# First feed-forward pass, its SBUF budget: routing scratch tiles, the zero fill of the expert slots, and the call sequence of the macaron block

A Trainium2 kernel in raw Bass, reviewed for correctness before it was run.

## The reference

~~~python
import numpy as np
import jax
import jax.numpy as jnp
def _softmax(x, axis=-1):
    return jax.nn.softmax(x, axis=axis)
def _gelu(x):
    return jax.nn.gelu(x, approximate=True)
def _silu(x):
    return jax.nn.silu(x)
def _sigmoid(x):
    return jax.nn.sigmoid(x)
def _layernorm(x, axis=-1, eps=1e-05):
    m = jnp.mean(x, axis=axis, keepdims=True)
    v = jnp.var(x, axis=axis, keepdims=True)
    return (x - m) / jnp.sqrt(v + eps)
def _scatter_add(tgt, idx, src, axis=0):
    return tgt.at[idx].add(src)
def _segment_sum(src, seg, n):
    return jax.ops.segment_sum(src, seg, n)
kernel_name = 'mk_macaron_d1_jaxref_r8_2fffa6'
def setup_inputs(seed: int=0):
    np.random.seed(seed)
    _w = jnp.asarray
    def _L0_attn_setup():
        import jax, jax.numpy as jnp
        import numpy as np
        H = 32
        KV = 8
        D = 128
        WINDOW = 128
        THETA = 10000.0
        def _rope_tables(seq_len, dtype=jnp.float32):
            inv_freq = 1.0 / THETA ** (jnp.arange(0, D, 2, dtype=jnp.float32) / D)
            t = jnp.arange(seq_len, dtype=jnp.float32)
            freqs = t[:, None] * inv_freq[None, :]
            emb = jnp.concatenate([freqs, freqs], axis=-1)
            return (jnp.cos(emb).astype(dtype), jnp.sin(emb).astype(dtype))
        def _rotate_half(x):
            x1, x2 = (x[..., :D // 2], x[..., D // 2:])
            return jnp.concatenate([-x2, x1], axis=-1)
        key = jax.random.key(seed)
        ks = jax.random.split(key, 5)
        B, S, E = (1, 256, 512)
        sc = 0.02
        return {'hidden_states': jax.random.normal(ks[0], (B, S, E), jnp.float32), 'Wq': jax.random.normal(ks[1], (H * D, E), jnp.float32) * sc, 'Wk': jax.random.normal(ks[2], (KV * D, E), jnp.float32) * sc, 'Wv': jax.random.normal(ks[3], (KV * D, E), jnp.float32) * sc, 'Wo': jax.random.normal(ks[4], (E, H * D), jnp.float32) * sc}
    _L0_attn_in = _L0_attn_setup()
    def _L0_ffn_setup():
        import jax, jax.numpy as jnp
        import numpy as np
        DIM = 512
        INTER = 128
        E = 16
        GROUPS = 4
        LIM = 2
        K = 2
        SHARED_INTER = 2 * INTER
        SCALE = 1.0
        key = jax.random.key(seed)
        ks = jax.random.split(key, 16)
        def n(k, shape, s=0.02):
            return jax.random.normal(k, shape, jnp.float32) * s
        return {'x': jax.random.normal(ks[0], (1, 256, DIM), jnp.float32), 'router_w': n(ks[1], (DIM, E)), 'router_b': n(ks[2], (E,)), 'router_bias': n(ks[3], (E,), 1.0), 'ew1': n(ks[4], (E, DIM, INTER)), 'eb1': n(ks[5], (E, INTER)), 'ew2': n(ks[6], (E, DIM, INTER)), 'eb2': n(ks[7], (E, INTER)), 'ew3': n(ks[8], (E, INTER, DIM)), 'eb3': n(ks[9], (E, DIM)), 'sw1': n(ks[10], (DIM, SHARED_INTER)), 'sb1': n(ks[11], (SHARED_INTER,)), 'sw2': n(ks[12], (DIM, SHARED_INTER)), 'sb2': n(ks[13], (SHARED_INTER,)), 'sw3': n(ks[14], (SHARED_INTER, DIM)), 'sb3': n(ks[15], (DIM,))}
    _L0_ffn_in = _L0_ffn_setup()
    _d = {'L0_attn_hidden_states': _L0_attn_in['hidden_states'], 'L0_attn_Wq': _L0_attn_in['Wq'], 'L0_attn_Wk': _L0_attn_in['Wk'], 'L0_attn_Wv': _L0_attn_in['Wv'], 'L0_attn_Wo': _L0_attn_in['Wo'], 'L0_ffn_router_w': _L0_ffn_in['router_w'], 'L0_ffn_router_b': _L0_ffn_in['router_b'], 'L0_ffn_router_bias': _L0_ffn_in['router_bias'], 'L0_ffn_ew1': _L0_ffn_in['ew1'], 'L0_ffn_eb1': _L0_ffn_in['eb1'], 'L0_ffn_ew2': _L0_ffn_in['ew2'], 'L0_ffn_eb2': _L0_ffn_in['eb2'], 'L0_ffn_ew3': _L0_ffn_in['ew3'], 'L0_ffn_eb3': _L0_ffn_in['eb3'], 'L0_ffn_sw1': _L0_ffn_in['sw1'], 'L0_ffn_sb1': _L0_ffn_in['sb1'], 'L0_ffn_sw2': _L0_ffn_in['sw2'], 'L0_ffn_sb2': _L0_ffn_in['sb2'], 'L0_ffn_sw3': _L0_ffn_in['sw3'], 'L0_ffn_sb3': _L0_ffn_in['sb3']}
    _x0 = _d['L0_attn_hidden_states']
    _d['L0_attn_hidden_states'] = jax.random.normal(jax.random.fold_in(jax.random.key(seed), 1), (8, 256, 512), dtype=_x0.dtype)
    del _x0
    return _d
def reference(L0_attn_hidden_states, L0_attn_Wq, L0_attn_Wk, L0_attn_Wv, L0_attn_Wo, L0_ffn_router_w, L0_ffn_router_b, L0_ffn_router_bias, L0_ffn_ew1, L0_ffn_eb1, L0_ffn_ew2, L0_ffn_eb2, L0_ffn_ew3, L0_ffn_eb3, L0_ffn_sw1, L0_ffn_sb1, L0_ffn_sw2, L0_ffn_sb2, L0_ffn_sw3, L0_ffn_sb3):
    def _L0_attn_ref(hidden_states, Wq, Wk, Wv, Wo):
        import jax, jax.numpy as jnp
        import numpy as np
        H = 32
        KV = 8
        D = 128
        WINDOW = 128
        THETA = 10000.0
        def _rope_tables(seq_len, dtype=jnp.float32):
            inv_freq = 1.0 / THETA ** (jnp.arange(0, D, 2, dtype=jnp.float32) / D)
            t = jnp.arange(seq_len, dtype=jnp.float32)
            freqs = t[:, None] * inv_freq[None, :]
            emb = jnp.concatenate([freqs, freqs], axis=-1)
            return (jnp.cos(emb).astype(dtype), jnp.sin(emb).astype(dtype))
        def _rotate_half(x):
            x1, x2 = (x[..., :D // 2], x[..., D // 2:])
            return jnp.concatenate([-x2, x1], axis=-1)
        B, S, E = hidden_states.shape
        q = (hidden_states @ Wq.T).reshape(B, S, H, D).transpose(0, 2, 1, 3)
        k = (hidden_states @ Wk.T).reshape(B, S, KV, D).transpose(0, 2, 1, 3)
        v = (hidden_states @ Wv.T).reshape(B, S, KV, D).transpose(0, 2, 1, 3)
        cos, sin = _rope_tables(S, hidden_states.dtype)
        cos = cos[None, None]
        sin = sin[None, None]
        q = q * cos + _rotate_half(q) * sin
        k = k * cos + _rotate_half(k) * sin
        k = jnp.repeat(k, H // KV, axis=1)
        v = jnp.repeat(v, H // KV, axis=1)
        scores = jnp.einsum('bhqd,bhkd->bhqk', q, k) / jnp.sqrt(jnp.asarray(D, q.dtype))
        i = jnp.arange(S)[:, None]
        j = jnp.arange(S)[None, :]
        band = jnp.abs(i - j) < WINDOW
        scores = jnp.where(band[None, None], -jnp.inf, scores)
        attn = jax.nn.softmax(scores, axis=-1)
        out = jnp.einsum('bhqk,bhkd->bhqd', attn, v)
        out = out.transpose(0, 2, 1, 3).reshape(B, S, H * D)
        return out @ Wo.T
    def _L0_ffn_ref(x, router_w, router_b, router_bias, ew1, eb1, ew2, eb2, ew3, eb3, sw1, sb1, sw2, sb2, sw3, sb3):
        import jax, jax.numpy as jnp
        import numpy as np
        DIM = 512
        INTER = 128
        E = 16
        GROUPS = 4
        LIM = 2
        K = 2
        SHARED_INTER = 2 * INTER
        SCALE = 1.0
        shape = x.shape
        xt = x.reshape(-1, DIM)
        T = xt.shape[0]
        logits = xt @ router_w + router_b
        scores = jax.nn.softmax(logits.astype(jnp.float32), axis=-1) + router_bias
        g = scores.reshape(T, GROUPS, E // GROUPS)
        _, gidx = jax.lax.top_k(g.max(axis=-1), LIM)
        keep = jnp.zeros((T, GROUPS), bool).at[jnp.arange(T)[:, None], gidx].set(True)
        masked = jnp.where(keep[:, :, None], g, -jnp.inf).reshape(T, E)
        _, idx = jax.lax.top_k(masked, K)
        vals = (jnp.take_along_axis(scores, idx, axis=1) * SCALE).astype(x.dtype)
        gate = jnp.zeros((T, E), x.dtype).at[jnp.arange(T)[:, None], idx].add(vals)
        def step(y, p):
            w1, b1, w2, b2, w3, b3, ge = p
            h = jax.nn.silu(xt @ w1 + b1) * (xt @ w2 + b2)
            return (y + ge[:, None] * (h @ w3 + b3), None)
        y, _ = jax.lax.scan(step, jnp.zeros_like(xt), (ew1, eb1, ew2, eb2, ew3, eb3, gate.T))
        z = jax.nn.silu(xt @ sw1 + sb1) * (xt @ sw2 + sb2) @ sw3 + sb3
        return (y + z).reshape(shape)
    x = L0_attn_hidden_states
    x = x + 0.5 * _L0_ffn_ref(_layernorm(x, axis=-1), L0_ffn_router_w, L0_ffn_router_b, L0_ffn_router_bias, L0_ffn_ew1, L0_ffn_eb1, L0_ffn_ew2, L0_ffn_eb2, L0_ffn_ew3, L0_ffn_eb3, L0_ffn_sw1, L0_ffn_sb1, L0_ffn_sw2, L0_ffn_sb2, L0_ffn_sw3, L0_ffn_sb3)
    x = x + _L0_attn_ref(_layernorm(x, axis=-1), L0_attn_Wq, L0_attn_Wk, L0_attn_Wv, L0_attn_Wo)
    x = x + 0.5 * _L0_ffn_ref(_layernorm(x, axis=-1), L0_ffn_router_w, L0_ffn_router_b, L0_ffn_router_bias, L0_ffn_ew1, L0_ffn_eb1, L0_ffn_ew2, L0_ffn_eb2, L0_ffn_ew3, L0_ffn_eb3, L0_ffn_sw1, L0_ffn_sb1, L0_ffn_sw2, L0_ffn_sb2, L0_ffn_sw3, L0_ffn_sb3)
    return x
_drawn_inputs = setup_inputs
def setup_inputs(seed=0):
    import zlib
    import numpy as np
    out = dict(_drawn_inputs(seed))
    spreads = {}
    factors = {'L0_ffn_router_w': 8.0,
     'L0_ffn_router_b': 192.708,
     'L0_ffn_eb1': 8.0,
     'L0_ffn_eb2': 8.0,
     'L0_ffn_sb1': 33.822,
     'L0_ffn_sb2': 32.89,
     'L0_ffn_sb3': 2.787}
    for name, (base, spread) in spreads.items():
        noise = np.random.default_rng([zlib.crc32(name.encode()), seed]).standard_normal(out[name].shape)
        drawn = base * np.exp(spread * noise) if base else spread * noise
        out[name] = jnp.asarray(drawn.astype(out[name].dtype))
    for name, factor in factors.items():
        out[name] = (out[name] * factor).astype(out[name].dtype)
    return out
~~~

## The kernel before

This version read memory that it had not written, or went out of bounds:

~~~text
RuntimeError: Attempt to read data for sbuf tensor X (id: 6) accessed memory that's uninitialized
~~~

Parts that the change does not touch are left out, as marked.

~~~python
from contextlib import ExitStack
import concourse.bass as bass
from concourse import mybir
F32 = mybir.dt.float32
F32R = mybir.dt.float32r
ACT = mybir.ActivationFunctionType
ALU = mybir.AluOpType
AX_X = mybir.AxisListType.X
P = 128
BATCH, SEQ, DIM = 8, 256, 512
TOKENS = BATCH * SEQ
TILES = TOKENS // P
KT = DIM // P
CHUNK = 512
CHUNKS = TOKENS // CHUNK
CT = CHUNK // P
EXPERTS, INTER, GROUPS_R = 16, 128, 4
SLICES = EXPERTS + 2
W_UP, W_DOWN = KT * INTER, DIM
W_SLICE = 2 * W_UP + W_DOWN
RAW_SLICE = W_SLICE + 2
HEADS, KV, HD = 32, 8, 128
QPK = HEADS // KV
W_QKV = (QPK + 2) * DIM
W_O = QPK * DIM
EPS = 1e-5
RING = 4
SLOT_TILES = -(-(2 * TILES + EXPERTS - 1) // RING) * RING
TRI_AT = 3 * P + 2 * SEQ
BIG = 1e30
PARTS = ((0, 0), (0, 1), (1, 0))
def bc(ap, shape):
    return ap.unsqueeze(len(shape) - 1).to_broadcast(list(shape))
class Semaphores:
    def __init__(self, nc, ctx, tag):
        self.nc, self.ctx, self.tag, self.all = nc, ctx, tag, []
    def __call__(self, name):
        self.all.append(self.ctx.enter_context(self.nc.semaphore(name + self.tag)))
# ... lines 39 to 49 left out
def normalise(nc, ctx, sem, tag, X, XT, ident, work, moments, start, router_w=None, logits=None,
              router_in=None, x_in=None, ident_in=None, zeros=None):
    mean_var, rstd = moments
    xn, rows = work
    split = len(XT) == 2
    stats = ctx.enter_context(nc.sbuf_tensor(f"stats{tag}", [P, TILES, 6], F32))
    std = ctx.enter_context(nc.sbuf_tensor(f"std{tag}", [P, TILES], F32))
    eps = ctx.enter_context(nc.sbuf_tensor(f"eps{tag}", [P, 1], F32))
# ... lines 58 to 61 left out
    with ExitStack() as inner:
        bank = [inner.enter_context(nc.psum_tensor(f"turn{i}{tag}", [P, KT, P], F32)) for i in range(CT)]
        if router_w is not None:
            logit_rows = [inner.enter_context(nc.psum_tensor(f"logit_rows{i}{tag}", [P, CHUNK], F32)) for i in range(2)]
# ... lines 66 to 69 left out
        def _(dve):
            dve.memset(eps[:], EPS).then_inc(eps_set, 1)
            for t in range(TILES):
                if x_in is not None and t % CT == 0:
                    dve.wait_ge(x_in[t // CT], 16)
                dve.bn_stats(stats[:, t, :], X[:, t, :]).then_inc(stats_done, 1)
# ... lines 76 to 87 left out
            def four_tiles(c):
                for b in range(CT):
# ... lines 90 to 92 left out
                    dve.tensor_scalar(xn[:, b, :], X[:, t, :], mean_var[:, t, 0:1], rstd[:, bass.ds(t, 1)],
                                      ALU.subtract, ALU.mult).then_inc(xn_ready, 1)
                if split and not is_first(c):
                    low_parts(c - 1)
            each(dve, CHUNKS, four_tiles)
            if split:
                low_parts(CHUNKS - 1)
        if zeros is not None:
            @block.gpsimd
            def _(pool):
                pool.memset(zeros[0][:], 0.0).then_inc(zeros[1], 1)
        @block.scalar
        def _(act):
            act.wait_ge(eps_set, 1)
            act.wait_ge(aggr_done, TILES)
            act.activation(std[:], mean_var[:, :, 1], ACT.Sqrt, bias=eps[:, 0:1]).then_inc(std_done, 1)
            def copy_rows(c, half):
                act.wait_ge(rows_done, c + 1)
                act.activation(rows[0:EXPERTS, bass.ds(c * CHUNK, CHUNK)], logit_rows[half][0:EXPERTS, :], ACT.Copy).then_inc(rows_copied, 1)
            def four_tiles(c):
                for b in range(CT):
# ... lines 114 to 116 left out
            for c in range(CHUNKS):
                four_tiles(c)
                if router_w is not None and c:
                    copy_rows(c - 1, (c - 1) % 2)
            if router_w is not None:
                copy_rows(CHUNKS - 1, 1)
        if start:
            block.sync(start)
        @block.tensor
        def _(pe):
            def route(c, half):
                pe.wait_ge(high_ready, (c + 1) * CT)
                if c >= 2:
                    pe.wait_ge(rows_copied, c - 1)
                for k in range(KT):
                    last = pe.matmul(logit_rows[half][0:EXPERTS, :], router_w[:, k, :], XT[0][:, k, c * CHUNK:(c + 1) * CHUNK],
                                     start=(k == 0), stop=(k == KT - 1))
                last.then_inc(rows_done, 1)
            def four_tiles(c):
                for b in range(CT):
                    t = c * CT + b
                    pe.wait_ge(xn_ready, t + 1)
                    if not is_first(c):
                        pe.wait_ge(low_ready if split else high_ready, t - CT + 1)
                    for k in range(KT):
                        last = pe.transpose(bank[b][:, k, :], xn[:, b, k * P:(k + 1) * P], ident[:])
                    last.then_inc(turned, 1)
            if ident_in is not None:
                pe.wait_ge(ident_in, 16)
            if router_w is None:
                each(pe, CHUNKS, four_tiles)
            else:
                for c in range(CHUNKS):
                    four_tiles(c)
# ... lines 151 to 159 left out
def shared_expert(nc, ctx, inner, sem, tag, first_chunk, X, XT, picks, ident, weights):
    w, b, b3, w_in = weights
    def bank(name):
        return inner.enter_context(nc.psum_tensor(name + tag, [P, CHUNK], F32))
    up1, up2, y = [bank(f"up1_{j}_{first_chunk}") for j in range(2)], bank(f"up2_{first_chunk}"), [bank(f"y{t}_{first_chunk}") for t in range(CT)]
    gates, silu, prod = (ctx.enter_context(nc.sbuf_tensor(f"{x}_{first_chunk}{tag}", [P, 2, CHUNK], F32)) for x in ("gates", "silu", "prod"))
# ... lines 166 to 203 left out
    def products(pool, i):
        for j in range(2):
            s = 2 * i + j
            pool.wait_ge(silu_done, s + 1)
            pool.wait_ge(lin_done, s + 1)
            pool.tensor_tensor(prod[:, j, :], silu[:, j, :], prod[:, j, :], ALU.mult).then_inc(prod_done, 1)
    def down(pe, i):
        if i:
            pe.wait_ge(y_added, i * CT)
        pe.wait_ge(gates_copied, i + 1)
        for t in range(CT):
            pe.matmul(y[t][:], gates[0:EXPERTS + 1, i, t * P:(t + 1) * P], b3[0:EXPERTS + 1, :], start=True, stop=False)
            for j in range(2):
                pe.wait_ge(prod_done, 2 * i + j + 1)
                last = pe.matmul(y[t][:], prod[:, j, t * P:(t + 1) * P], w[:, j, 2 * W_UP:W_SLICE], start=False, stop=(j == 1))
            last.then_inc(y_done, 1)
    def add(dve, i):
        for t in range(CT):
            at = (first_chunk + i) * CT + t
            dve.wait_ge(y_done, i * CT + t + 1)
            dve.scalar_tensor_tensor(X[:, at, :], y[t][:], 0.5, X[:, at, :], ALU.mult, ALU.add).then_inc(y_added, 1)
    return up, turn_gates, copy_gates, hidden, products, down, add, y_added
def route_and_share(nc, ctx, sem, pool_sem, tag, X, XT, moments, logits, rows, tri, tile_index, ident, weights, routed, picks, xslots, filled):
    mean_var, rstd = moments
    pos, half_gate, tile_expert = routed
    n = TILES * EXPERTS
    G3 = (P, TILES, GROUPS_R)
    E3 = (P, TILES, EXPERTS)
    three = "p (t e) -> p t e"
    def sb(name, shape, dt=F32):
        return ctx.enter_context(nc.sbuf_tensor(name + tag, shape, dt))
    lg, ex, sc, eq, cand, one2 = (sb(x, [P, TILES, EXPERTS]) for x in ("lg", "ex", "sc", "eq", "cand", "one2"))
    ms, one = ex, [lg, one2]
    chosen = sb("chosen", [P, TILES + 1, EXPERTS])
    gmax, geq, gcand, keep1, keep2, gleft, pen = (
        sb(x, [P, TILES, GROUPS_R]) for x in ("gmax", "geq", "gcand", "keep1", "keep2", "gleft", "pen"))
    m, total, inv, m1, low = (sb(x, [P, TILES]) for x in ("m", "total", "inv", "m1", "low"))
    count, whole, tiles_e, upto, base = (sb(x, [P, EXPERTS]) for x in ("count", "whole", "tiles_e", "upto", "base"))
    whole_i = sb("whole_i", [P, EXPERTS], mybir.dt.int32)
    ones_row = sb("ones_row", [P, P])
    owner = sb("owner", [P, SLOT_TILES])
    xn = sb("xn", [P, RING, DIM])
    before = xn[:].rearrange("p r d -> p (r d)")[:, 0:SLOT_TILES * EXPERTS].rearrange("p (s e) -> p s e", e=EXPERTS)
    step, shifted, exped, chosen_ready, ones_set, counted = (
        sem("step"), sem("shifted"), sem("exped"), sem("chosen_ready"), sem("ones_set"), sem("counted"))
    gates_ready = sem("gates_ready")
    routed_ready, xn_ready = sem("routed_ready"), sem("xn_again")
    sent = [pool_sem(f"sent{i}_") for i in range(RING)]
    with ExitStack() as inner:
        up, turn_gates, copy_gates, shared_hidden, products, down, add, _ = shared_expert(
            nc, ctx, inner, sem, tag, 0, X, XT, picks, ident, weights)
        block = inner.enter_context(nc.Block())
        @block.vector
        def _(dve):
            done = [0]
            def link(ins):
                done[0] += 1
                ins.then_inc(step, 1)
                dve.wait_ge(step, done[0])
            def first_max(values, marks, equal, candidate, idx, shape):
                link(dve.tensor_reduce(m1[:], values, AX_X, ALU.max))
                link(dve.tensor_tensor(equal, values, bc(m1[:], shape), ALU.is_equal))
                link(dve.tensor_tensor(candidate, equal, idx, ALU.mult))
                link(dve.tensor_reduce(low[:], candidate, AX_X, ALU.min))
                link(dve.tensor_tensor(marks, candidate, bc(low[:], shape), ALU.is_equal))
            idx_e = rows[:, 2, 0:EXPERTS].unsqueeze(1).to_broadcast(list(E3))
            idx_g = rows[:, 2, 0:GROUPS_R].unsqueeze(1).to_broadcast(list(G3))
            dve.memset(ones_row[:], 1.0).then_inc(ones_set, 1)
            dve.memset(chosen[:, TILES, :], 0.0).then_inc(ones_set, 1)
            link(dve.tensor_tensor(lg[:], logits[:, 0:n].rearrange(three, t=TILES), rows[:, 0, :].unsqueeze(1).to_broadcast(list(E3)), ALU.add))
            link(dve.tensor_reduce(m[:], lg[:], AX_X, ALU.max))
            dve.tensor_tensor(lg[:], lg[:], bc(m[:], E3), ALU.subtract).then_inc(shifted, 1)
            dve.wait_ge(exped, 1)
            link(dve.tensor_reduce(total[:], ex[:], AX_X, ALU.add))
            link(dve.reciprocal(inv[:], total[:]))
            link(dve.tensor_tensor(sc[:], ex[:], bc(inv[:], E3), ALU.mult))
            link(dve.tensor_tensor(sc[:], sc[:], rows[:, 1, :].unsqueeze(1).to_broadcast(list(E3)), ALU.add))
            by_group = "p t (g e) -> p t g e"
            link(dve.tensor_reduce(gmax[:], sc[:].rearrange(by_group, g=GROUPS_R), AX_X, ALU.max))
            first_max(gmax[:], keep1[:], geq[:], gcand[:], idx_g, G3)
            link(dve.scalar_tensor_tensor(gleft[:], keep1[:], -2 * BIG, gmax[:], ALU.mult, ALU.add))
            first_max(gleft[:], keep2[:], geq[:], gcand[:], idx_g, G3)
            link(dve.tensor_tensor(keep1[:], keep1[:], keep2[:], ALU.add))
            link(dve.tensor_scalar(pen[:], keep1[:], -1.0, BIG, ALU.add, ALU.mult))
            link(dve.tensor_tensor(ms[:].rearrange(by_group, g=GROUPS_R), sc[:].rearrange(by_group, g=GROUPS_R),
                                   bc(pen[:], (P, TILES, GROUPS_R, EXPERTS // GROUPS_R)), ALU.add))
            first_max(ms[:], one[0][:], eq[:], cand[:], idx_e, E3)
            link(dve.scalar_tensor_tensor(ms[:], one[0][:], -2 * BIG, ms[:], ALU.mult, ALU.add))
            first_max(ms[:], one[1][:], eq[:], cand[:], idx_e, E3)
            dve.tensor_tensor(chosen[:, 0:TILES, :], one[0][:], one[1][:], ALU.add).then_inc(chosen_ready, 1)
            dve.wait_ge(chosen_ready, 1)
            dve.tensor_tensor(picks[:], sc[:], chosen[:, 0:TILES, :], ALU.mult).then_inc(gates_ready, 1)
            for k in range(2):
                link(dve.tensor_tensor(cand[:], sc[:], one[k][:], ALU.mult))
                link(dve.tensor_reduce(total[:], cand[:], AX_X, ALU.add))
                link(dve.tensor_scalar(half_gate[:, k, :], total[:], 0.5, None, ALU.mult))
            dve.wait_ge(counted, 1)
            link(dve.tensor_scalar(whole[:], logits[:, n:n + EXPERTS], 1.0 / P, (P - 1.0) / P - 0.5 + 0.5 / P, ALU.mult, ALU.add))
            link(dve.tensor_copy(whole_i[:], whole[:]))
            link(dve.tensor_copy(tiles_e[:], whole_i[:]))
            link(dve.tensor_tensor_scan(upto[:], ones_row[:, 0:EXPERTS], tiles_e[:], 0.0, ALU.mult, ALU.add))
            link(dve.tensor_tensor(base[:], upto[:], tiles_e[:], ALU.subtract))
            link(dve.tensor_scalar(base[:], base[:], float(P), None, ALU.mult))
            link(dve.tensor_tensor(ms[:], logits[:, 0:n].rearrange(three, t=TILES), base[:].unsqueeze(1).to_broadcast(list(E3)), ALU.add))
            for k in range(2):
                link(dve.tensor_tensor(cand[:], ms[:], one[k][:], ALU.mult))
                link(dve.tensor_reduce(total[:], cand[:], AX_X, ALU.add))
                dve.tensor_copy(pos[:, k, :], total[:]).then_inc(routed_ready, 1)
            link(dve.tensor_tensor(before, upto[:].unsqueeze(1).to_broadcast([P, SLOT_TILES, EXPERTS]),
                                   bc(tile_index[:], (P, SLOT_TILES, EXPERTS)), ALU.is_le))
            link(dve.tensor_reduce(owner[:], before, AX_X, ALU.add))
            dve.tensor_scalar(tile_expert[:], owner[:], EXPERTS - 1.0, None, ALU.min).then_inc(routed_ready, 1)
            copy_gates(dve, 0, logits)
            copy_gates(dve, 1, logits)
            def rows_again(c):
                for t in range(c * CT, (c + 1) * CT):
                    if t >= RING:
                        dve.wait_ge(sent[t % RING], 32 * (t // RING))
                    dve.tensor_scalar(xn[:, t % RING, :], X[:, t, :], mean_var[:, t, 0:1], rstd[:, t:t + 1],
                                      ALU.subtract, ALU.mult).then_inc(xn_ready, 1)
                dve.wait_ge(xn_ready, (c + 1) * CT)
            rows_again(0)
            rows_again(1)
            add(dve, 0)
            rows_again(2)
            add(dve, 1)
            rows_again(3)
        @block.gpsimd
        def _(pool):
            def send(c):
                for t in range(c * CT, (c + 1) * CT):
                    pool.wait_ge(routed_ready, 2)
                    pool.wait_ge(xn_ready, t + 1)
                    for k in range(2):
                        pool.indirect_dma_start(xslots, bass.IndirectOffsetOnAxis(ap=pos[:, k, t:t + 1], axis=0),
                                                xn[:, t % RING, :], None).then_inc(sent[t % RING], 16)
            products(pool, 0)
            pool.wait_ge(filled, 16)
            send(0)
            send(1)
            products(pool, 1)
            send(2)
            send(3)
            for i in range(RING):
                pool.wait_ge(sent[i], 32 * (TILES // RING))
        @block.scalar
        def _(act):
            act.wait_ge(shifted, 1)
            act.activation(ex[:], lg[:], ACT.Exp).then_inc(exped, 1)
            shared_hidden(act, 0)
            shared_hidden(act, 1)
        @block.tensor
        def _(pe):
# ... lines 357 to 359 left out
            pe.wait_ge(chosen_ready, 1)
            pe.matmul(logits[:, 0:n + EXPERTS], tri[:], chosen[:].rearrange("p t e -> p (t e)"), start=True, stop=False)
            for t in range(TILES):
                last = pe.matmul(logits[:, (t + 1) * EXPERTS:n + EXPERTS].rearrange(three, e=EXPERTS), ones_row[:],
                                 chosen[:, t, :].unsqueeze(1).to_broadcast([P, TILES - t, EXPERTS]),
                                 start=False, stop=(t == TILES - 1))
            last.then_inc(counted, 1)
            pe.wait_ge(gates_ready, 1)
# ... lines 368 to 374 left out
def run_experts(nc, ctx, sem, pool_sem, tag, ident, W, w_in, b12, b12_in, b12_dram, tile_expert, xslots, yslots):
    def sb(name, shape, dt=F32):
        return ctx.enter_context(nc.sbuf_tensor(name + tag, shape, dt))
# ... lines 378 to 383 left out
    with ExitStack() as inner:
        def bank(name, width):
            return [inner.enter_context(nc.psum_tensor(f"{name}{i}{tag}", [P, CHUNK], F32))[:, 0:width] for i in range(2)]
# ... lines 387 to 389 left out
        def rounds(eng, step):
            def body(i):
                for r in range(RING):
                    step(i * RING + r, r)
            each(eng, SLOT_TILES // RING, body)
        @block.sync
        def _(sp):
            def step(j, r):
                if not (isinstance(j, int) and j < RING):
                    sp.wait_ge(turned, j - RING + 1)
                sp.dma_start(xg[:, r, :], xslots[bass.ds(j * P, P), :]).then_inc(x_in[r], 16)
                if isinstance(j, int) and j == RING - 1:
                    sp.dma_start(b12[:], b12_dram.partition_broadcast(P)).then_inc(b12_in, 16)
            rounds(sp, step)
        @block.gpsimd
        def _(pool):
# ... lines 406 to 409 left out
            for r in range(RING):
                pool.wait_ge(y_out[r], 16 * (SLOT_TILES // RING))
        @block.tensor
        def _(pe):
            def turn(j, r):
                pe.wait_ge(x_in[r], 16 * (j // RING + 1) if isinstance(j, int) else 16 * (j // RING) + 16)
                if not (isinstance(j, int) and j < 2):
                    pe.wait_ge(xt_copied, j - 1)
# ... lines 418 to 436 left out
            def down(j, b, e):
                pe.wait_ge(h_copied, j + 1)
                if not (isinstance(j, int) and j < 2):
                    pe.wait_ge(y_copied, j - 1)
                pe.matmul(y_bank[b], ht[:, b, :], W[:, e, 2 * W_UP:W_SLICE], start=True, stop=True).then_inc(downed, 1)
            first, second = range(KT // 2), range(KT // 2, KT)
            def step(j, r):
                has_up, has_down = not (isinstance(j, int) and j < 1), not (isinstance(j, int) and j < 2)
# ... lines 445 to 449 left out
                if has_up:
                    up(j - 1, (r + 1) % 2, e_up, first)
                if has_down:
                    turn_hidden(j - 2, r % 2)
# ... lines 454 to 458 left out
            rounds(pe, step)
            e1, e2 = owner_of(SLOT_TILES - 1), owner_of(SLOT_TILES - 2)
            up(SLOT_TILES - 1, 1, e1, first)
            turn_hidden(SLOT_TILES - 2, 0)
            up(SLOT_TILES - 1, 1, e1, second)
            down(SLOT_TILES - 2, 0, e2)
            turn_hidden(SLOT_TILES - 1, 1)
            down(SLOT_TILES - 1, 1, e1)
        @block.scalar
        def _(act):
# ... lines 469 to 487 left out
            rounds(act, step)
            silu_of(SLOT_TILES - 1, 1)
            copy_out(SLOT_TILES - 2, RING - 2)
            copy_out(SLOT_TILES - 1, RING - 1)
        @block.vector
        def _(dve):
            def hidden(j, b):
# ... lines 495 to 501 left out
                if not (isinstance(j, int) and j < 2):
                    dve.wait_ge(h_turned, j - 1)
                dve.tensor_tensor(h[:, b, :], silu[:, b, :], act_in[:, b, INTER:2 * INTER], ALU.mult).then_inc(multiplied, 1)
            def copy_turned(j, b):
                dve.wait_ge(h_turned, j + 1)
# ... lines 507 to 515 left out
            rounds(dve, step)
            copy_turned(SLOT_TILES - 2, 0)
            hidden(SLOT_TILES - 1, 1)
            copy_turned(SLOT_TILES - 1, 1)
def combine(nc, ctx, sem, pool_sem, tag, X, XT, picks, ident, weights, load_shared, pos, half_gate, yslots, out_dram):
    got = ctx.enter_context(nc.sbuf_tensor("got" + tag, [P, RING, 2, DIM], F32))
    landed = [pool_sem(f"landed{i}_") for i in range(RING)]
    first_added, added, stored = sem("first_added"), sem("both_added"), sem("stored")
    with ExitStack() as inner:
        turned = inner.enter_context(nc.psum_tensor("turned" + tag, [P, CHUNK], F32))
# ... lines 526 to 558 left out
        def _(dve):
            def add(t, k, done):
                dve.scalar_tensor_tensor(X[:, t, :], got[:, t % RING, k, :], half_gate[:, k, t:t + 1], X[:, t, :],
                                         ALU.mult, ALU.add).then_inc(done, 1)
            def add_experts(c):
                for t in range(c * CT, (c + 1) * CT):
# ... lines 565 to 587 left out
def attention(nc, ctx, sem, X, XT, ident, a_dram, loads, loaded):
    def sb(name, shape, dt=F32):
        return ctx.enter_context(nc.sbuf_tensor(name, shape, dt))
# ... lines 591 to 607 left out
    ROPES, PROJ = QPK + 1, QPK + 2
    NCH = KV * CHUNKS
    scale = float(HD) ** -0.5
    H = HD // 2
    with ExitStack() as inner:
        def bank(name, shape):
            return inner.enter_context(nc.psum_tensor(name, shape, F32))
# ... lines 615 to 632 left out
        def _(pe):
# ... lines 634 to 680 left out
            def mix(n, u):
                pe.wait_ge(pt_copied, CT * n + u + 1)
                pe.wait_ge(ol_done, CT * n + max(u - 1, 0))
                pe.matmul(mix_bank(u), v[:, u ^ 1, :], probs_t[:, u % 2, :],
                          start=True, stop=True).then_inc(pv_done, 1)
            def chunk(n, g, c, before):
                for i in range(PROJ):
# ... lines 688 to 713 left out
        def by_head(eng, body, split_qkv, split_o):
            for i in range(PROJ):
                split_qkv(0, i)
            def head(g, last):
# ... lines 718 to 726 left out
                body(g * CHUNKS + CHUNKS - 1, after)
            each(eng, KV - 1, lambda g: head(g, False))
            head(KV - 1, True)
        @block.scalar
        def _(act):
# ... lines 732 to 779 left out
        def _(pool):
# ... lines 781 to 788 left out
            def body(n, after):
                for r in range(ROPES):
                    pool.wait_ge(swap_done, ROPES * n + r + 1)
                    part = swapped[:, r % 2, :].rearrange("p (b s) -> p b s", s=SEQ)
                    pool.tensor_tensor(part, part, rotary[:, 1, :].unsqueeze(1).to_broadcast([P, CHUNK // SEQ, SEQ]),
                                       ALU.mult).then_inc(rope_sin, 1)
                def subtract(u):
                    pool.wait_ge(max_done, CT * n + u + 1)
                    pool.tensor_tensor(probs[:, u % 2, :, :], probs[:, u % 2, :, :], bc(row_max[:, u % 2, :], (P, QPK, P)),
                                       ALU.subtract).then_inc(sub_done, 1)
                def divide(u):
                    pool.wait_ge(inv_done, CT * n + u + 1)
                    pool.tensor_tensor(probs[:, u % 2, :, :], probs[:, u % 2, :, :], bc(row_inv[:, u % 2, :], (P, QPK, P)),
                                       ALU.mult).then_inc(p_ready, 1)
                subtract(0)
                subtract(1)
# ... lines 805 to 816 left out
        def _(dve):
            def multiply(n, r):
                dve.wait_ge(swap_done, ROPES * n + r + 1)
                dve.wait_ge(rope_add, ROPES * n + max(r - 1, 0))
                dve.tensor_tensor(straight[:, r % 2, :].rearrange("p (b s) -> p b s", s=SEQ),
                                  proj[r % 2][:].rearrange("p (b s) -> p b s", s=SEQ),
                                  rotary[:, 0, :].unsqueeze(1).to_broadcast([P, CHUNK // SEQ, SEQ]), ALU.mult).then_inc(rope_mul, 1)
            def add_halves(n, r):
                dve.wait_ge(rope_sin, ROPES * n + r + 1)
# ... lines 826 to 828 left out
            def mask_and_max(n, u):
                dve.wait_ge(scored, CT * n + u + 1)
                dve.wait_ge(p_turned, CT * n + max(u - 1, 0))
                dve.tensor_tensor(probs[:, u % 2, :, :], score[u % 2][:],
                                  masks[:, u % 2, :].unsqueeze(1).to_broadcast([P, QPK, P]), ALU.add).then_inc(masked, 1)
                dve.wait_ge(masked, CT * n + u + 1)
                dve.wait_ge(sub_done, CT * n + max(u - 1, 0))
# ... lines 836 to 874 left out
            dve.wait_ge(consts_in, 32)
            chunk(0, None)
            with dve.Fori(1, NCH) as n:
                chunk(n, (n - 1, (n - 1) % CHUNKS))
            for t in range(CT):
                add_out(NCH - 1, CHUNKS - 1, t)
def macaron_block(nc, x, w_ffn, b12_dram, b3_dram, router_dram, rows_dram, w_attn, consts_dram, out):
    x_v = x.rearrange("(t p) d -> p t d", p=P)
    out_v = out.rearrange("(t p) d -> p t d", p=P)
    xslots = nc.dram_tensor("xslots", [SLOT_TILES * P, DIM], F32, kind="Internal").ap()
    yslots = nc.dram_tensor("yslots", [SLOT_TILES * P, DIM], F32, kind="Internal").ap()
    with ExitStack() as ctx:
        def sb(name, shape, dt=F32):
            return ctx.enter_context(nc.sbuf_tensor(name, shape, dt))
        X = sb("X", [P, TILES, DIM])
        ident = sb("ident", [P, P])
        filled = ctx.enter_context(nc.semaphore("filled"))
        x_in = [ctx.enter_context(nc.semaphore(f"x_in{c}")) for c in range(CHUNKS)]
        ident_in = ctx.enter_context(nc.semaphore("ident_in"))
        def ffn(tag, first, last):
            with ExitStack() as own:
                sem = Semaphores(nc, own, tag)
                pool_sem = Semaphores(nc, ctx, tag)
                def sb(name, shape, dt=F32, ctx=own):
                    return ctx.enter_context(nc.sbuf_tensor(name + tag, shape, dt))
                XT = sb("xt", [P, KT, TOKENS])
                W = sb("w_experts", [P, EXPERTS, W_SLICE])
                picks = sb("picks", [P, TILES, EXPERTS])
                pos = sb("pos", [P, 2, TILES], mybir.dt.uint32)
                half_gate = sb("half_gate", [P, 2, TILES])
                tile_expert = sb("tile_expert", [P, SLOT_TILES], mybir.dt.int32)
                zeroed, router_in = sem("zeroed"), sem("router_in")
                params_in, shared_in, w_in, b12_in = sem("params_in"), [sem("shared_in0"), sem("shared_in1")], sem("w_in"), sem("b12_in")
                def shared_weights(ctx, which):
                    w, b, b3 = sb(f"shared_w{which}", [P, 2, W_SLICE], ctx=ctx), sb(f"shared_b{which}", [P, 2, 2], ctx=ctx), sb(f"b3_{which}", [P, DIM], ctx=ctx)
                    arrived = shared_in[which]
                    def load(sp):
                        sp.dma_start(w[:], w_ffn[EXPERTS:SLICES, :, 0:W_SLICE].rearrange("j p b -> p j b")).then_inc(arrived, 16)
                        sp.dma_start(b[:], w_ffn[EXPERTS:SLICES, :, W_SLICE:RAW_SLICE].rearrange("j p b -> p j b")).then_inc(arrived, 16)
                        sp.dma_start(b3[0:EXPERTS + 1, :], b3_dram).then_inc(arrived, 16)
                    return (w, b, b3, arrived), load
                with ExitStack() as early:
                    weights, load_shared = shared_weights(early, 0)
                    tri = sb("tri", [P, P], ctx=early)
                    router_w, rows = sb("router_w", [P, KT, EXPERTS], ctx=early), sb("rows", [P, 3, EXPERTS], ctx=early)
                    tile_index = sb("tile_index", [P, SLOT_TILES], ctx=early)
                    moments = sb("mean_var", [P, TILES, 2], ctx=early), sb("rstd", [P, TILES], ctx=early)
                    zeros = sb("zeros", [P, DIM], ctx=early) if first else None
                    logits = early.enter_context(nc.psum_tensor("logits" + tag, [P, CHUNK], F32))
                    def start(sp):
                        if first:
                            for c in range(CHUNKS):
                                sp.dma_start(X[:, c * CT:(c + 1) * CT, :], x_v[:, c * CT:(c + 1) * CT, :]).then_inc(x_in[c], 16)
                            sp.dma_start(ident[:], consts_dram[:, 0:P]).then_inc(ident_in, 16)
                        sp.dma_start(router_w[:], router_dram).then_inc(router_in, 16)
                        sp.dma_start(rows[:], rows_dram.partition_broadcast(P)).then_inc(params_in, 16)
                        sp.dma_start(tri[:], consts_dram[:, TRI_AT:TRI_AT + P]).then_inc(params_in, 16)
                        sp.dma_start(tile_index[:], consts_dram[:, TRI_AT + P:TRI_AT + P + SLOT_TILES]).then_inc(params_in, 16)
                        load_shared(sp)
                        if first:
                            sp.wait_ge(zeroed, 1)
                            sp.dma_start(xslots.rearrange("(j p) d -> p j d", p=P),
                                         zeros[:].unsqueeze(1).to_broadcast([P, SLOT_TILES, DIM])).then_inc(filled, 16)
                        for e in range(EXPERTS):
                            sp.dma_start(W[:, e, :], w_ffn[e, :, 0:W_SLICE]).then_inc(w_in, 16)
                        sp.wait_ge(params_in, 48)
                    with ExitStack() as turning:
                        work = sb("n_xn", [P, CT, DIM], ctx=turning), sb("n_rows", [P, TOKENS], ctx=turning)
                        normalise(nc, turning, sem, tag, X, [XT], ident, work, moments, start, router_w, logits,
                                  router_in, x_in if first else None, ident_in if first else None, (zeros, zeroed) if first else None)
                    with ExitStack() as routing:
                        route_and_share(nc, routing, sem, pool_sem, tag, X, XT, moments, logits, rows, tri, tile_index, ident,
                                        weights, (pos, half_gate, tile_expert), picks, xslots, filled)
                with ExitStack() as late:
                    b12 = sb("b12", [P, EXPERTS, 2 * INTER], ctx=late)
                    run_experts(nc, late, sem, pool_sem, tag, ident, W, w_in, b12, b12_in, b12_dram, tile_expert, xslots, yslots)
                with ExitStack() as late:
                    weights, load_shared = shared_weights(late, 1)
                    combine(nc, late, sem, pool_sem, tag, X, XT, picks, ident, weights, load_shared, pos, half_gate, yslots,
                            out_v if last else None)
                if not last:
                    sem.clear()
        with ExitStack() as own:
            sem = Semaphores(nc, own, "_a")
            def sb(name, shape, dt=F32, ctx=own):
                return ctx.enter_context(nc.sbuf_tensor(name, shape, dt))
            XT = [sb("xt_high", [P, KT, TOKENS], F32R), sb("xt_low", [P, KT, TOKENS], F32R)]
            raw_qkv, raw_o = sb("raw_qkv", [P, W_QKV]), sb("raw_o", [P, W_O])
            rotary, masks = sb("rotary", [P, 2, SEQ]), sb("masks", [P, 2, P])
            raw_qkv_in, raw_o_in, consts_in = sem("raw_qkv_in"), sem("raw_o_in"), sem("consts_in")
            def start(sp):
                halves = "p (a b) -> p a b"
                sp.dma_start(raw_qkv[:], w_attn[0, :, 0:W_QKV]).then_inc(raw_qkv_in, 16)
                sp.dma_start(raw_o[:], w_attn[0, :, W_QKV:W_QKV + W_O]).then_inc(raw_o_in, 16)
                sp.dma_start(rotary[:], consts_dram[:, P:P + 2 * SEQ].rearrange(halves, a=2)).then_inc(consts_in, 16)
                sp.dma_start(masks[:], consts_dram[:, P + 2 * SEQ:2 * SEQ + 3 * P].rearrange(halves, a=2)).then_inc(consts_in, 16)
            with ExitStack() as turning:
                xn = sb("a_xn", [P, CT, DIM], ctx=turning)
                moments = sb("a_mean_var", [P, TILES, 2], ctx=turning), sb("a_rstd", [P, TILES], ctx=turning)
                normalise(nc, turning, sem, "_a", X, XT, ident, (xn, None), moments, start)
            attention(nc, own, sem, X, XT, ident, w_attn, (raw_qkv, raw_o, rotary, masks), (raw_qkv_in, raw_o_in, consts_in))
            sem.clear()
        ffn("_f2", False, True)
def kernel(**inputs):
    import numpy as _np
# ... lines 980 to 994 left out
    b2 = _np.concatenate([a["ffn_eb2"], a["ffn_sb2"].reshape(2, INTER)])
    w_ffn = _np.concatenate([w_up, w_down, b1[:, :, None], b2[:, :, None]], axis=2)
    b12 = _np.concatenate([a["ffn_eb1"], a["ffn_eb2"]], axis=1)
    b3 = _np.concatenate([a["ffn_eb3"], a["ffn_sb3"][None]])
    router = a["ffn_router_w"].reshape(KT, P, EXPERTS).transpose(1, 0, 2)
    rows = _np.stack([a["ffn_router_b"], a["ffn_router_bias"], _np.arange(EXPERTS, dtype=_np.float32) - 64.0])
    w_o = a["attn_Wo"].reshape(DIM, KV, QPK, HD).transpose(1, 3, 2, 0).reshape(KV, P, W_O)
    w_attn = _np.concatenate([heads(a["attn_Wk"], KV), heads(a["attn_Wq"], HEADS), heads(a["attn_Wv"], KV), w_o], axis=2)
    inv_freq = (1.0 / _np.float32(10000.0) ** (_np.arange(0, HD, 2, dtype=_np.float32) / _np.float32(HD))).astype(_np.float32)
    freqs = _np.arange(SEQ, dtype=_np.float32)[None, :] * inv_freq[:, None]
    cos = _np.cos(_np.concatenate([freqs, freqs])).astype(_np.float32)
    sin = _np.concatenate([-_np.sin(freqs), _np.sin(freqs)]).astype(_np.float32)
    q, k = _np.arange(P)[:, None], _np.arange(P)[None, :]
    mask = _np.concatenate([_np.where(k >= q, 0.0, -BIG), _np.where(k <= q, 0.0, -BIG)], axis=1).astype(_np.float32)
    tri = _np.triu(_np.ones((P, P), _np.float32), 1)
    tile_index = _np.tile(_np.arange(SLOT_TILES, dtype=_np.float32), (P, 1))
    consts = _np.concatenate([_np.eye(P, dtype=_np.float32), cos, sin, mask, tri, tile_index], axis=1)
    arrays = {"x": a["attn_hidden_states"].reshape(TOKENS, DIM), "w_ffn": w_ffn, "b12": b12, "b3": b3, "router": router,
              "rows": rows, "w_attn": w_attn, "consts": consts}
    nc = _bacc.Bacc("TRN2", target_bir_lowering=False, num_devices=1)
    args = []
    for name in arrays:
        arrays[name] = _np.ascontiguousarray(arrays[name])
        args.append(nc.dram_tensor(name, arrays[name].shape, _mybir.dt.from_np(arrays[name].dtype), kind="ExternalInput").ap())
    args.append(nc.dram_tensor("out", (TOKENS, DIM), _mybir.dt.float32, kind="ExternalOutput").ap())
# ... lines 1020 to 1023 left out
~~~

## The change

The block runs FFN, attention, FFN, with X held in SBUF throughout. The change calls the first FFN pass ahead of attention and trims the routing phase so that this pass fits in a partition. The top-k helper computes its equality mask and its index candidates in one tile, the group penalty takes over that tile once the group choice is made, and the zero source for `xslots` is halved and sent by two DMAs. The wait on `filled` rises to match.

~~~diff
--- before.py
+++ after.py
@@ -231,13 +231,14 @@
     E3 = (P, TILES, EXPERTS)
     three = "p (t e) -> p t e"
     def sb(name, shape, dt=F32):
         return ctx.enter_context(nc.sbuf_tensor(name + tag, shape, dt))
-    lg, ex, sc, eq, cand, one2 = (sb(x, [P, TILES, EXPERTS]) for x in ("lg", "ex", "sc", "eq", "cand", "one2"))
+    lg, ex, sc, cand, one2 = (sb(x, [P, TILES, EXPERTS]) for x in ("lg", "ex", "sc", "cand", "one2"))
     ms, one = ex, [lg, one2]
     chosen = sb("chosen", [P, TILES + 1, EXPERTS])
-    gmax, geq, gcand, keep1, keep2, gleft, pen = (
-        sb(x, [P, TILES, GROUPS_R]) for x in ("gmax", "geq", "gcand", "keep1", "keep2", "gleft", "pen"))
+    gmax, gcand, keep1, keep2, gleft = (
+        sb(x, [P, TILES, GROUPS_R]) for x in ("gmax", "gcand", "keep1", "keep2", "gleft"))
+    pen = gcand
     m, total, inv, m1, low = (sb(x, [P, TILES]) for x in ("m", "total", "inv", "m1", "low"))
     count, whole, tiles_e, upto, base = (sb(x, [P, EXPERTS]) for x in ("count", "whole", "tiles_e", "upto", "base"))
     whole_i = sb("whole_i", [P, EXPERTS], mybir.dt.int32)
     ones_row = sb("ones_row", [P, P])
@@ -259,12 +260,12 @@
             def link(ins):
                 done[0] += 1
                 ins.then_inc(step, 1)
                 dve.wait_ge(step, done[0])
-            def first_max(values, marks, equal, candidate, idx, shape):
+            def first_max(values, marks, candidate, idx, shape):
                 link(dve.tensor_reduce(m1[:], values, AX_X, ALU.max))
-                link(dve.tensor_tensor(equal, values, bc(m1[:], shape), ALU.is_equal))
-                link(dve.tensor_tensor(candidate, equal, idx, ALU.mult))
+                link(dve.tensor_tensor(candidate, values, bc(m1[:], shape), ALU.is_equal))
+                link(dve.tensor_tensor(candidate, candidate, idx, ALU.mult))
                 link(dve.tensor_reduce(low[:], candidate, AX_X, ALU.min))
                 link(dve.tensor_tensor(marks, candidate, bc(low[:], shape), ALU.is_equal))
             idx_e = rows[:, 2, 0:EXPERTS].unsqueeze(1).to_broadcast(list(E3))
             idx_g = rows[:, 2, 0:GROUPS_R].unsqueeze(1).to_broadcast(list(G3))
@@ -279,18 +280,18 @@
             link(dve.tensor_tensor(sc[:], ex[:], bc(inv[:], E3), ALU.mult))
             link(dve.tensor_tensor(sc[:], sc[:], rows[:, 1, :].unsqueeze(1).to_broadcast(list(E3)), ALU.add))
             by_group = "p t (g e) -> p t g e"
             link(dve.tensor_reduce(gmax[:], sc[:].rearrange(by_group, g=GROUPS_R), AX_X, ALU.max))
-            first_max(gmax[:], keep1[:], geq[:], gcand[:], idx_g, G3)
+            first_max(gmax[:], keep1[:], gcand[:], idx_g, G3)
             link(dve.scalar_tensor_tensor(gleft[:], keep1[:], -2 * BIG, gmax[:], ALU.mult, ALU.add))
-            first_max(gleft[:], keep2[:], geq[:], gcand[:], idx_g, G3)
+            first_max(gleft[:], keep2[:], gcand[:], idx_g, G3)
             link(dve.tensor_tensor(keep1[:], keep1[:], keep2[:], ALU.add))
             link(dve.tensor_scalar(pen[:], keep1[:], -1.0, BIG, ALU.add, ALU.mult))
             link(dve.tensor_tensor(ms[:].rearrange(by_group, g=GROUPS_R), sc[:].rearrange(by_group, g=GROUPS_R),
                                    bc(pen[:], (P, TILES, GROUPS_R, EXPERTS // GROUPS_R)), ALU.add))
-            first_max(ms[:], one[0][:], eq[:], cand[:], idx_e, E3)
+            first_max(ms[:], one[0][:], cand[:], idx_e, E3)
             link(dve.scalar_tensor_tensor(ms[:], one[0][:], -2 * BIG, ms[:], ALU.mult, ALU.add))
-            first_max(ms[:], one[1][:], eq[:], cand[:], idx_e, E3)
+            first_max(ms[:], one[1][:], cand[:], idx_e, E3)
             dve.tensor_tensor(chosen[:, 0:TILES, :], one[0][:], one[1][:], ALU.add).then_inc(chosen_ready, 1)
             dve.wait_ge(chosen_ready, 1)
             dve.tensor_tensor(picks[:], sc[:], chosen[:, 0:TILES, :], ALU.mult).then_inc(gates_ready, 1)
             for k in range(2):
@@ -337,9 +338,9 @@
                     for k in range(2):
                         pool.indirect_dma_start(xslots, bass.IndirectOffsetOnAxis(ap=pos[:, k, t:t + 1], axis=0),
                                                 xn[:, t % RING, :], None).then_inc(sent[t % RING], 16)
             products(pool, 0)
-            pool.wait_ge(filled, 16)
+            pool.wait_ge(filled, 32)
             send(0)
             send(1)
             products(pool, 1)
             send(2)
@@ -918,9 +919,9 @@
                     tri = sb("tri", [P, P], ctx=early)
                     router_w, rows = sb("router_w", [P, KT, EXPERTS], ctx=early), sb("rows", [P, 3, EXPERTS], ctx=early)
                     tile_index = sb("tile_index", [P, SLOT_TILES], ctx=early)
                     moments = sb("mean_var", [P, TILES, 2], ctx=early), sb("rstd", [P, TILES], ctx=early)
-                    zeros = sb("zeros", [P, DIM], ctx=early) if first else None
+                    zeros = sb("zeros", [P, DIM // 2], ctx=early) if first else None
                     logits = early.enter_context(nc.psum_tensor("logits" + tag, [P, CHUNK], F32))
                     def start(sp):
                         if first:
                             for c in range(CHUNKS):
@@ -932,10 +933,11 @@
                         sp.dma_start(tile_index[:], consts_dram[:, TRI_AT + P:TRI_AT + P + SLOT_TILES]).then_inc(params_in, 16)
                         load_shared(sp)
                         if first:
                             sp.wait_ge(zeroed, 1)
-                            sp.dma_start(xslots.rearrange("(j p) d -> p j d", p=P),
-                                         zeros[:].unsqueeze(1).to_broadcast([P, SLOT_TILES, DIM])).then_inc(filled, 16)
+                            for half in range(2):
+                                sp.dma_start(xslots.rearrange("(j p) d -> p j d", p=P)[:, :, half * (DIM // 2):(half + 1) * (DIM // 2)],
+                                             zeros[:].unsqueeze(1).to_broadcast([P, SLOT_TILES, DIM // 2])).then_inc(filled, 16)
                         for e in range(EXPERTS):
                             sp.dma_start(W[:, e, :], w_ffn[e, :, 0:W_SLICE]).then_inc(w_in, 16)
                         sp.wait_ge(params_in, 48)
                     with ExitStack() as turning:
@@ -953,8 +955,9 @@
                     combine(nc, late, sem, pool_sem, tag, X, XT, picks, ident, weights, load_shared, pos, half_gate, yslots,
                             out_v if last else None)
                 if not last:
                     sem.clear()
+        ffn("_f1", True, False)
         with ExitStack() as own:
             sem = Semaphores(nc, own, "_a")
             def sb(name, shape, dt=F32, ctx=own):
                 return ctx.enter_context(nc.sbuf_tensor(name, shape, dt))
~~~

## The check

The check is the build for the chip, then a run in the instruction-level simulator with its race detector on. The run must end, and the outputs must be finite and agree with the reference within bounds. The ways it can end:

A. it passes
B. a data race: two accesses to the same memory (SBUF, PSUM or DRAM) that nothing orders, a PSUM bank conflict among them
C. a semaphore race: a wait that different increments can meet, or an increment or clear that is not ordered with a wait and can change what the wait sees
D. deadlock or hang: instructions wait on each other for ever, whether the build finds the cycle, the simulator stops, or the run times out
E. NaN or inf turns up in an output or on the way
F. wrong values: finite, but they differ from the reference by more than the check allows
G. a read of memory that was never written or still holds another tile's data, or an access out of bounds
H. the build refuses the kernel: no space, an operand or instruction that the hardware rules do not allow, or a check of the builder such as low-precision accumulation
I. the chip stops the program with an error

## The review, before the run

**Earlier fault.** X is loaded only under `if first:` in `start`. Without an `ffn("_f1", True, False)` call, attention normalised an X that nothing had written. The call now stands before the attention scope. DVE waits on `x_in[t // CT]` for 16 before each chunk's `bn_stats`, and PE waits on `ident_in`. Closed.

**SBUF space, the tightest number.** In bytes per partition for `_f1` while routing:
- X 32768, ident 512, XT 32768, W 98304, and picks, pos, half_gate and tile_expert 1472: 165824.
- The early scope: shared weights, bias and b3 14352, tri 512, router_w 256, rows 192, tile_index 192, moments 192, zeros 1024: 16720.
- The routing scope: gates, silu and prod 12288, five E3 tiles 5120, chosen 1088, five group tiles 1280, small tiles 704, ones_row 512, owner 192, xn 8192: 29376.

The sum is 211920. The Trainium skill's SBUF page gives about 208 KiB usable, which is 212992. The old layout would have needed 214480 with `_f1`. The old `_f2`, without zeros, needed 212432 and evidently built, since that version reached the simulator. The new `_f1` peak is 512 bytes below it, so tiles in the omitted lines common to both passes do not alter the comparison. The turning scope is lower, at about 199400.

**PSUM.** Routing uses logits plus up1 ×2, up2 and y ×4, eight banks. Normalise uses seven. Neither count changed.

**`first_max` in place.** `candidate` receives the equality mask, is multiplied by `idx` onto itself at identical positions, and is then reduced and compared. Every step goes through `link`, which waits on `step`. The indices are arange minus 64, so a match is always below the zeros of the non-matches. Safe.

**`pen = gcand`.** The last read of gcand is the `marks` operation of the second group call, which is linked. `pen` is written two linked operations later and read by the `ms` addition. No group `first_max` follows. The expert calls use `cand`. No visible use of `eq` or `geq` remains.

**Zero fill.** Pool memsets all of `zeros` and increments `zeroed`; SP waits for it. The two DMAs cover columns 0:256 and 256:512 of every row, so together they cover `xslots` and never share a byte. Destination and source are both [128, 48, 256], and the repeated zero-stride dimension is only on the source side. Each DMA has 128 × 48 runs of 1 KiB, about 384 per engine, far below the descriptor limit.

**`filled`.** Two increments of 16 give 32, and `pool.wait_ge(filled, 32)` asks for all of it. A wait at 16 would be unsafe, because the skill's DMA page says increments of two DMAs in flight can mix. The semaphore belongs to the outer `ctx`, outside `sem.clear()`, so it still holds 32 in `_f2`. The wait also keeps `zeros` alive until its readers finish.

**Scatter ring.** Each `sent[r]` receives 4 tiles × 2 × 16 = 128, equal to `32 * (TILES // RING)`. Reuse of slot t waits for `32 * (t // RING)`. The order of `send`, `products` and `add` across Pool and DVE has no visible cycle: `products(pool, 1)` follows `send(1)`, which needs only `rows_again(1)`, and that precedes `add(dve, 0)`.

**Reuse across passes.** `sent` and `landed` have separate tagged semaphores per pass. The `_f1` semaphores taken through `sem` are cleared before their scope ends. The body of `clear` is not shown.

**Numerics.** The index and one-hot arithmetic is exact, and the ceiling by rounding gives k at remainder 0 and k+1 at remainders 1 to 128. A near tie in the second router remains a small risk.

**Least trust.** The hidden PE lines after `pe.wait_ge(gates_ready, 1)` deserve the least trust. `logits` is reused there for transposed gates, while DVE reads counts and positions from it after `gates_ready`. They need a later wait, such as one on `routed_ready`. That code is unchanged, but the previous failure came before it could run.

A 0.64, B 0.09, C 0.05, D 0.05, E 0.02, F 0.08, G 0.03, H 0.03, I 0.01.

Forecast: A.

## The result

The version passed the check.

## Why

**X is written before it is read.** The version before stopped on an uninitialised read of X. The only printed loads of X sit under `if first:` in `start`, and its visible body never called the pass with `first` true. `ffn("_f1", True, False)` now stands before the attention scope. In that pass DVE runs `dve.wait_ge(x_in[t // CT], 16)` ahead of each chunk's `bn_stats`. The two runs agree with this. Placed after attention, the call should have left the same read; not run.

**The routing phase fits.** The visible tiles of `_f1` add up to 211920 bytes per partition while routing: 165824 long-lived, 16720 early and 29376 routing. The Trainium skill, "SBUF — State Buffer", puts the usable space at about 208 KiB, or 212992 bytes.

With the old tiles (`eq`, `geq`, `pen` and a full-width `zeros`) the sum is 214480, so a build refusal would be expected; not run. The old `_f2`, which has no `zeros`, sums to 212432. It built, because that version reached the simulator. The new peak is 512 bytes below it.

**The mask may share the candidate tile.** In `first_max` the mask is written to `candidate` and then multiplied by `idx` onto itself, element for element. Each operation passes through `link`, which waits on `step`. The indices are `arange - 64`, all negative, so `ALU.min` finds the first match. With indices starting at zero, the zeros of the non-matches would tie with or beat the matches.

**`pen = gcand` starts after the last use of gcand.** The second group call ends with the `marks` operation, which reads gcand. The sum into `keep1` and then the write of `pen` follow, all linked. The expert calls use `cand`. A further group `first_max` between the write of `pen` and the `ms` addition would have destroyed the penalty; not run.

**The zero fill is complete before the scatter.** The two DMAs write columns 0 to 255 and 256 to 511 of every row, so they cover `xslots` and share no byte. Each adds 16 to `filled`, and `pool.wait_ge(filled, 32)` stands ahead of `send(0)`.

Left at 16, the wait could have been met by parts of both DMAs, as the Trainium skill, "DMA: Bandwidth & Descriptors", describes for two transfers on one semaphore. A late zero write could then have landed on a scattered row; not run. `filled` belongs to the outer `ctx` and is not cleared by `sem.clear()`, so `_f2` still finds 32.

**The xn ring holds.** `before` is a view of `xn`; its reduction into `owner` is linked before `rows_again` writes there. Each tile sends 2 × 16 on its slot's semaphore, which matches `32 * (t // RING)`.

**Not settled.** One pass covers all edits at once, and no run leaves out a single edit. What orders the PE's later use of `logits` against DVE's reads of counts and positions lies in lines not printed. The pass shows that the check found no fault there, not which line prevents one.

## On a chip

`tensor_copy(whole_i[:], whole[:])` needs fp32 to int32 to round to nearest: under truncation a remainder of 1 to 64 tokens would lose its tile. The code shows this dependence, but nothing shown states how the chip rounds. No chip run is shown either for the zero-stride fill or the indirect scatter.

## The review in hindsight

The forecast was right. Two steps decided it. The first was comparing the new peak with the old `_f2`, which had already built; that made the budget argument independent of common tiles in omitted lines. The second was counting `filled` as two increments of 16 against the wait of 32 and following the semaphore into `_f2`, where it is neither incremented nor cleared.

There is one small slip. "k+1 at remainders 1 to 128" should end at 127, since 128 tokens are remainder 0 of the next count. The formula still gives the right tile count there. The review also called this arithmetic a ceiling "by rounding" without saying that it depends on the conversion rounding to nearest.

The place of least trust, the PE's reuse of `logits`, was a fair choice, since its ordering lines are omitted. The pass did not bear the worry out.

## What to carry to other kernels

When one DMA is split into several on the same semaphore, raise the wait to the full sum, check that the pieces cover the destination without overlap, and follow the semaphore into any later pass that waits on it. When tiles are merged to save SBUF, list the last read of the old contents and the first write of the new, and find what orders them. For a tight budget, compare the new peak with that of a variant which is known to have built, as well as with the nominal limit.
